# A change to a kernel

A Trainium2 kernel in Tile. Each change is traced through the code before it is run; then its result is given, and at the end why.

## The inputs

From the reference program:

~~~python
kernel_name = 'mk_gnn_resnorm_d1_gnn_r8_f15b8b'
def setup_inputs(seed: int=0):
    np.random.seed(seed)
    _w = jnp.asarray
    def _rec_inputs():
        import jax
        import jax.numpy as jnp
        _gk = jax.random.key(seed)
        x = -0.0002117 + 1 * jax.random.normal(jax.random.fold_in(_gk, 1), (6250, 256), jnp.float32)
        src = jax.random.randint(jax.random.fold_in(_gk, 2), (100000,), 0, 6250, jnp.int32)
        dst = jnp.minimum((6250 * jax.random.uniform(jax.random.fold_in(_gk, 3), (100000,)) ** 2.0).astype(jnp.int32), 49999)
        _o = jnp.argsort(dst, stable=True)
        src = src[_o]
        dst = dst[_o]
        return (x, src, dst)
    x, src, dst = _rec_inputs()
    def _L0_gnn_setup():
        import jax, jax.numpy as jnp
        import numpy as np
        N_NODES = 12500
        N_EDGES = 200000
        NFEAT, NHID, NCLASS = (256, 512, 256)
        def _init_params(key):
            ks = jax.random.split(key, 8)
            s = 0.02
            p = {'W1a': jax.random.normal(ks[0], (NFEAT, NHID), jnp.float32) * s, 'b1a': jnp.zeros((NHID,), jnp.float32), 'W1b': jax.random.normal(ks[1], (NHID, NHID), jnp.float32) * s, 'b1b': jnp.zeros((NHID,), jnp.float32), 'W2a': jax.random.normal(ks[2], (NHID, NHID), jnp.float32) * s, 'b2a': jnp.zeros((NHID,), jnp.float32), 'W2b': jax.random.normal(ks[3], (NHID, NCLASS), jnp.float32) * s, 'b2b': jnp.zeros((NCLASS,), jnp.float32), 'eps1': jnp.zeros((), jnp.float32), 'eps2': jnp.zeros((), jnp.float32)}
            return p
        def _gin_agg(h, src, dst, eps, n_nodes):
            agg = jax.ops.segment_sum(h[src], dst, num_segments=n_nodes)
            return (1.0 + eps) * h + agg
        key = jax.random.key(seed)
        kx, ke, kp = jax.random.split(key, 3)
        x = jax.random.normal(kx, (N_NODES, NFEAT), jnp.float32)
        edge_index = jax.random.randint(ke, (2, N_EDGES), 0, N_NODES, jnp.int64)
        inp = {'x': x, 'edge_index': edge_index}
        inp.update(_init_params(kp))
        return inp
    _L0_gnn_all = _L0_gnn_setup()
    _L0_gnn_in = {k: v for k, v in _L0_gnn_all.items() if k in ('W1a', 'b1a', 'W1b', 'b1b', 'W2a', 'b2a', 'W2b', 'b2b', 'eps1', 'eps2')}
    del _L0_gnn_all
    return {'x': x, 'src': src, 'dst': dst, 'L0_gnn_W1a': _L0_gnn_in['W1a'], 'L0_gnn_b1a': _L0_gnn_in['b1a'], 'L0_gnn_W1b': _L0_gnn_in['W1b'], 'L0_gnn_b1b': _L0_gnn_in['b1b'], 'L0_gnn_W2a': _L0_gnn_in['W2a'], 'L0_gnn_b2a': _L0_gnn_in['b2a'], 'L0_gnn_W2b': _L0_gnn_in['W2b'], 'L0_gnn_b2b': _L0_gnn_in['b2b'], 'L0_gnn_eps1': _L0_gnn_in['eps1'], 'L0_gnn_eps2': _L0_gnn_in['eps2']}
~~~

## The kernel

This version passes the check below. Parts that the changes do not touch are left out, as marked.

~~~python
import math
from contextlib import ExitStack
import concourse.bass as bass
import concourse.tile as tile
from concourse import mybir
from concourse.masks import make_identity
from concourse._compat import with_exitstack
F32 = mybir.dt.float32
I32 = mybir.dt.int32
AF = mybir.ActivationFunctionType
ALU = mybir.AluOpType
AX = mybir.AxisListType
P = 128
EPS_LN = 1e-5
GRP = 6
AHEAD = 20
HEAVY = 4
W = 10
RANGE = 4
PACE = 1.1
TILES = 4
SIGMAS = 6.5
NACC = 4
GGRP = 4
GAHEAD = 6
BLK = 512
def deviation(e, E):
    return SIGMAS * math.sqrt(max(e, 1) * max(1.0 - e / E, 0.0)) + 24
def counted(N, E):
    def node(e):
        return N * min((e + deviation(e, E)) / E, 1.0) ** 2
    def span(e, n):
        per = E * E / (2.0 * N * e)
        root = (SIGMAS + math.sqrt(SIGMAS * SIGMAS + 4 * n)) / 2
        return root * root / per + 2
    total = pairs = 0
    while node((total + GRP) * P) < HEAVY * P and span((total + GRP) * P, P) <= W:
        total += GRP
    while pairs + 2 <= total and span((pairs + 2) * P, 2 * P) <= W:
        pairs += 2
    return total, pairs
def places(N, E):
    step = GRP * P
    groups = -(-E // step)
    def node(e, side):
        return N * min(max((e + side * deviation(e, E)) / E, 0.0), 1.0) ** 2
    lo = [int(node(step * g, -1)) // P for g in range(groups)]
    hi = [min(int(node(step * g, 1)), N - 1) // P + 1 for g in range(groups)]
    return lo, hi
@with_exitstack
def tile_gin_residual_layernorm(
    ctx: ExitStack,
    tc: tile.TileContext,
    x: bass.AP,
# ... lines 55 to 67 left out
):
    nc = tc.nc
    N, D = x.shape
    E = src.shape[0]
    H = w1a.shape[1]
    KD, KH = D // P, H // P
    NT = -(-N // P)
    NCH = -(-E // P)
    lo, hi = places(N, E)
    NG = len(lo)
    NC, NC2 = counted(N, E)
    G0 = NC // GRP
    NCP = NG * GRP
    KM = max(h - l for l, h in zip(lo, hi)) + 1
    PAD = N
    ROWS = -(-(N + 1 + P) // P) * P
    const = ctx.enter_context(tc.tile_pool(name="const", bufs=1))
    dram = ctx.enter_context(tc.tile_pool(name="dram", bufs=1, space=bass.MemoryType.DRAM))
    h1 = dram.tile([N, H], F32, name="h1")
    srcs = const.tile([P, NCP], I32, name="srcs")
    dsti = const.tile([P, NCP], I32, name="dsti")
    dstf = const.tile([P, NCP], F32, name="dstf")
    slot = const.tile([P, NCP], F32, name="slot")
    nc.gpsimd.memset(srcs, 0)
    nc.gpsimd.memset(dsti, 0)
    ident = const.tile([P, P], F32, name="ident")
    make_identity(nc, ident)
    iota = const.tile([P, P], F32, name="iota")
    nc.gpsimd.iota(iota, pattern=[[1, P]], base=0, channel_multiplier=0,
                   allow_small_or_imprecise_dtypes=True)
    part = const.tile([P, 1], F32, name="part")
    nc.gpsimd.iota(part, pattern=[[0, 1]], base=0, channel_multiplier=1,
                   allow_small_or_imprecise_dtypes=True)
    first = const.tile([P, P], F32, name="first")
    nc.vector.memset(first, 0.0)
    nc.vector.memset(first[0:1, :], 1.0)
    ones = const.tile([P, 1], F32, name="ones")
    nc.vector.memset(ones, 1.0)
    lowest = const.tile([P, NG], F32, name="lowest")
    highest = const.tile([P, NG], F32, name="highest")
# ... lines 108 to 115 left out
    mask = const.tile([P, KM, NG], F32, name="mask")
    flag = const.tile([1, 1], I32, name="flag")
    near = const.tile([P, NC], F32, name="near")
    start = const.tile([1, NC], I32, name="start")
    with tc.tile_pool(name="prep", bufs=2) as prep, tc.tile_pool(
        name="prepp", bufs=2, space=bass.MemoryType.PSUM
    ) as prepp:
        full = E // P
        rest = E - full * P
        for a, to in ((dst, dsti), (src, srcs)):
            for c0 in range(0, NCH, P):
                m = min(P, NCH - c0)
                raw = prep.tile([P, P], I32, tag="raw", name="raw", bufs=4)
# ... lines 129 to 142 left out
                rawf = prep.tile([P, P], F32, tag="rawf", name="rawf", bufs=4)
                nc.vector.tensor_copy(rawf[:m], raw[:m])
                tp = prepp.tile([P, P], F32, tag="tp", name="tp")
# ... lines 146 to 148 left out
        sloti = prep.tile([P, NCP], I32, tag="sloti", name="sloti", bufs=1)
# ... lines 150 to 155 left out
        bp = prepp.tile([P, NG], F32, tag="bp", name="bp", bufs=1)
# ... lines 157 to 159 left out
        base = prep.tile([P, NG], F32, tag="base", name="base", bufs=1)
        nc.vector.tensor_copy(base, bp)
        basei = prep.tile([P, NG], I32, tag="basei", name="basei", bufs=1)
        nc.vector.tensor_copy(basei, base)
        tb = prep.tile([P, NG], I32, tag="tb", name="tb", bufs=1)
        nc.vector.tensor_scalar(tb, basei, 7, None, op0=ALU.arith_shift_right)
        wb = prep.tile([P, NG], I32, tag="wb", name="wb", bufs=1)
        nc.vector.tensor_scalar(wb, basei, P - 1, None, op0=ALU.bitwise_and)
        own = prep.tile([P, NG], F32, tag="own", name="own", bufs=1)
        nc.vector.scalar_tensor_tensor(own, wb, part, tb, op0=ALU.is_gt, op1=ALU.add)
# ... lines 170 to 172 left out
        diff = prep.tile([P, NG, GRP], F32, tag="diff", name="diff", bufs=1)
# ... lines 174 to 182 left out
        bad = prep.tile([P, 7], F32, tag="bad", name="bad", bufs=1)
        worst = prep.tile([P, 7], F32, tag="worst", name="worst", bufs=1)
        nc.vector.tensor_reduce(worst[:, 0:1], flat, axis=AX.X, op=ALU.max)
        nc.vector.tensor_reduce(worst[:, 1:2], flat, axis=AX.X, op=ALU.min)
        room = prep.tile([P, 2, NG], F32, tag="room", name="room", bufs=1)
# ... lines 188 to 192 left out
        cp = prepp.tile([P, NC], F32, tag="cp", name="cp", bufs=1)
# ... lines 194 to 206 left out
        nc.vector.tensor_reduce(worst[:, 6:7], dstf[:, :NC], axis=AX.X, op=ALU.max)
        nc.vector.tensor_scalar(bad[:, 4:5], worst[:, 4:5], float(W - 1), None, op0=ALU.is_gt)
        nc.vector.tensor_scalar(bad[:, 5:6], worst[:, 5:6], 0.0, None, op0=ALU.is_lt)
        nc.vector.tensor_scalar(
            bad[:, 6:7], worst[:, 6:7], float(HEAVY * P - 1), None, op0=ALU.is_gt
        )
        fp = prepp.tile([1, 7], F32, tag="fp", name="fp", bufs=1)
        nc.tensor.matmul(fp, ones, bad, start=True, stop=True)
        fsum = prep.tile([1, 1], F32, tag="fsum", name="fsum", bufs=1)
        nc.vector.tensor_reduce(fsum, fp, axis=AX.X, op=ALU.add)
        nc.vector.tensor_copy(flag, fsum)
    e1 = const.tile([P, 2], F32, name="e1")
    nc.scalar.dma_start(e1[:, 0:1], eps1.partition_broadcast(P))
    nc.scalar.dma_start(e1[:, 1:2], eps2.partition_broadcast(P))
    nc.vector.tensor_scalar(e1, e1, 1.0, None, op0=ALU.add)
    def weight(w, kk, width, name):
        t = const.tile([P, kk, width], F32, name=name)
        nc.scalar.dma_start(t, w.rearrange("(k p) f -> p k f", p=P))
        return t
    w1a_s = weight(w1a, KD, H, "w1a_s")
    w1b_s = weight(w1b, KH, H, "w1b_s")
    w2a_s = weight(w2a, KH, H, "w2a_s")
    w2b_s = weight(w2b, KH, D, "w2b_s")
    b1a_s = const.tile([P, KH], F32, name="b1a_s")
    b2a_s = const.tile([P, KH], F32, name="b2a_s")
    with nc.allow_non_contiguous_dma(reason="biases, one value per partition"):
        nc.scalar.dma_start(b1a_s, b1a.rearrange("(k p) -> p k", p=P))
        nc.scalar.dma_start(b2a_s, b2a.rearrange("(k p) -> p k", p=P))
    b1b_s = const.tile([P, H], F32, name="b1b_s")
    b2b_s = const.tile([P, D], F32, name="b2b_s")
    nc.scalar.dma_start(b1b_s, b1b.partition_broadcast(P))
    nc.scalar.dma_start(b2b_s, b2b.partition_broadcast(P))
    lneps = const.tile([P, 1], F32, name="lneps")
    nc.vector.memset(lneps, EPS_LN)
    def rows(t):
        return min(P, N - t * P)
    def norm(pool, y, m, r):
        st = pool.tile([P, 6], F32, tag="st", name="st", bufs=3)
        nc.vector.bn_stats(st[:m], y[:m])
        mv = pool.tile([P, 2], F32, tag="mv", name="mv", bufs=3)
        nc.vector.bn_aggr(mv[:m], st[:m])
        sd = pool.tile([P, 1], F32, tag="sd", name="sd", bufs=3)
        nc.scalar.activation(sd[:m], mv[:m, 1:2], AF.Sqrt, bias=lneps[:m])
        rs = pool.tile([P, 1], F32, tag="rs", name="rs", bufs=3)
        nc.vector.reciprocal(rs[:m], sd[:m])
        o = pool.tile([P, D], F32, tag="o", name="o", bufs=3)
        nc.vector.tensor_scalar(
            o[:m], y[:m], mv[:m, 0:1], rs[:m], op0=ALU.subtract, op1=ALU.mult
        )
        nc.sync.dma_start(out[r : r + m, :], o[:m])
    def ordered(ctx):
        psum = ctx.enter_context(tc.tile_pool(name="psum", bufs=2, space=bass.MemoryType.PSUM))
        odram = ctx.enter_context(
            tc.tile_pool(name="odram", bufs=1, space=bass.MemoryType.DRAM)
        )
        ctx.enter_context(tc.manual_schedule())
        iop = psum.tile([P, P], F32, tag="iop", name="iop", bufs=1)
        nc.vector.tensor_copy(iop, iota)
        order = list(range(G0, NG))
        chunks = [c for g in order for c in range(g * GRP, min((g + 1) * GRP, NCH))]
        NGC = len(chunks)
        place = {c: i for i, c in enumerate(chunks)}
        first_use, last_use = {}, {}
        for k, g in enumerate(order):
            for t in range(lo[g], min(hi[g], NT - 1) + 1):
                first_use.setdefault(t, k)
                last_use[t] = k
        heavy = list(range(HEAVY))
        apart = [t for t in heavy if t not in last_use]
        ts = sorted(last_use, key=last_use.get)
        tail = [t for t in ts if last_use[t] == len(order) - 1]
        ts = [t for t in ts if t not in tail]
        blocks = [sorted(apart)] if apart else []
        blocks += [sorted(ts[i : i + TILES]) for i in range(0, len(ts), TILES)]
        blocks.append(sorted(tail))
        ranges = [range(k, min(k + RANGE, NT)) for k in range(0, NT, RANGE)]
        counts = odram.tile([len(ranges), HEAVY, P, RANGE * P], F32, name="counts")
        def layer(number, ctx, table, width, scale, wa, ba, wb, wide, finish):
            kk = width // P
            edge = ctx.enter_context(tc.tile_pool(name=f"edge{number}", bufs=3))
            dense = ctx.enter_context(tc.tile_pool(name=f"dense{number}", bufs=2))
            acc = {}
            gathered = {}
            sels = {}
            left = {t: (len(ranges) if t < HEAVY else 0) for t in range(NT)}
            def seed(t):
                m = rows(t)
                a = edge.tile([P, width], F32, tag="acc", name="acc", bufs=16)
                if m < P:
                    nc.vector.memset(a, 0.0)
                nc.sync.dma_start(a[:m], table[t * P : t * P + m, :])
                nc.scalar.activation(a[:m], a[:m], AF.Copy, scale=scale[:m])
                acc[t] = a
            def gather(i):
                if i >= NGC:
                    return
                c = chunks[i]
                g = edge.tile([P, width], F32, tag="g", name="g", bufs=AHEAD + 2)
                nc.gpsimd.indirect_dma_start(
                    out=g, out_offset=None, in_=table,
                    in_offset=bass.IndirectOffsetOnAxis(ap=srcs[:, c : c + 1], axis=0),
                )
                gathered[c] = g
            def select(g):
                c0 = g * GRP
                n = min(GRP, NCH - c0)
                sel = edge.tile([P, GRP, P], F32, tag="sel", name="sel", bufs=4)
                nc.vector.tensor_tensor(
                    sel[:, :n, :], iop.unsqueeze(1).to_broadcast([P, n, P]),
                    slot[:, c0 : c0 + n].unsqueeze(2).to_broadcast([P, n, P]), op=ALU.is_equal,
                )
                sels[g] = sel
            def block(ts):
                nb = sum(rows(t) for t in ts)
                zt = dense.tile([P, kk, TILES * P], F32, tag="zt", name="zt")
                for i, t in enumerate(ts):
                    m = rows(t)
                    pt = psum.tile([P, kk, P], F32, tag="mm", name="pt", bufs=4)
                    a = acc.pop(t)
                    for k in range(kk):
                        nc.tensor.transpose(
                            pt[:, k, :m], a[:m, k * P : (k + 1) * P], ident[:m, :m]
                        )
                    nc.scalar.copy(zt[:, :, i * P : i * P + m], pt[:, :, :m])
                    yield 0.11 * kk
                ht = dense.tile([P, KH, TILES * P], F32, tag="ht", name="ht")
                for f in range(KH):
                    ph = psum.tile([P, TILES * P], F32, tag="mm", name="ph", bufs=4)
                    for k in range(kk):
                        nc.tensor.matmul(
                            ph[:, :nb], wa[:, k, f * P : (f + 1) * P], zt[:, k, :nb],
                            start=(k == 0), stop=(k == kk - 1),
                        )
                    nc.scalar.activation(ht[:, f, :nb], ph[:, :nb], AF.Relu, bias=ba[:, f : f + 1])
                    yield 0.00167 * kk * nb
                for i, t in enumerate(ts):
                    m = rows(t)
                    po = psum.tile([P, wide], F32, tag="mm", name="po", bufs=4)
                    for f in range(KH):
                        nc.tensor.matmul(
                            po[:m], ht[:, f, i * P : i * P + m], wb[:, f, :],
                            start=(f == 0), stop=(f == KH - 1),
                        )
                    finish(dense, t, m, po)
                    yield 0.00167 * KH * wide
            def products(table_of):
                for r, ks in enumerate(ranges):
                    n = len(ks)
                    xr = dense.tile([P, RANGE, width], F32, tag="xr", name="xr")
                    whole = min(n, N // P - ks[0])
                    if whole:
                        nc.sync.dma_start(
                            xr[:, :whole, :],
                            table[ks[0] * P : (ks[0] + whole) * P, :].rearrange(
                                "(k p) d -> p k d", p=P
                            ),
                        )
                    if whole < n:
                        k = ks[-1]
                        nc.sync.dma_start(xr[: rows(k), whole, :], table[k * P : N, :])
                    for t in heavy:
                        cf = dense.tile([P, RANGE, P], F32, tag="cf", name="cf", bufs=3)
                        table_of(cf, r, ks, t)
                        pm = psum.tile([P, width], F32, tag="pm", name="pm", bufs=3)
                        for i, k in enumerate(ks):
                            m = rows(k)
                            nc.tensor.matmul(
                                pm, cf[:m, i, :], xr[:m, i, :], start=(i == 0), stop=(i == n - 1)
                            )
                        nc.vector.tensor_tensor(acc[t], pm, acc[t], op=ALU.add)
                        left[t] -= 1
                        yield 0.00167 * n * width
            def load_counts(cf, r, ks, t):
                nc.sync.dma_start(
                    cf[:, : len(ks), :].rearrange("p k j -> p (k j)"),
                    counts[r, t, :, : len(ks) * P],
                )
            def counting():
                room = HEAVY * P + W
                at = edge.tile([P, NT, room], mybir.dt.uint16, tag="at", name="at", bufs=1)
                for k in range(0, NT, 7):
                    nc.vector.memset(at[:, k : k + 7, :], 0)
                    yield 1.0
                F16 = mybir.dt.float16
                wide = edge.tile([P, NT * W], F16, tag="wide", name="wide", bufs=1)
                nc.gpsimd.iota(wide, pattern=[[1, NT * W]], base=0, channel_multiplier=0,
                               allow_small_or_imprecise_dtypes=True)
                si = edge.tile([P, NC], I32, tag="si", name="si", bufs=2)
                nc.vector.tensor_scalar(si, srcs[:, :NC], P - 1, None, op0=ALU.bitwise_and)
                low = edge.tile([P, NC], F32, tag="low", name="low", bufs=1)
                nc.vector.tensor_copy(low, si)
                si = edge.tile([P, NC], I32, tag="si", name="si", bufs=2)
                nc.vector.tensor_scalar(si, srcs[:, :NC], 7, None, op0=ALU.arith_shift_right)
                place = edge.tile([P, NC], F32, tag="place", name="place", bufs=1)
                nc.vector.tensor_copy(place, si)
                nc.vector.scalar_tensor_tensor(
                    place, place, float(W), near, op0=ALU.mult, op1=ALU.add
                )
                yield 3.0
                todo = [(c, 2) for c in range(0, NC2, 2)] + [(c, 1) for c in range(NC2, NC)]
                ready = []
                sums = []
                def make(c, n):
                    pair = []
                    for i in range(c, c + n):
                        a = edge.tile([P, P], F16, tag="ca", name="ca", bufs=6)
                        nc.vector.tensor_scalar(
                            a, wide[:, :P], low[:, i : i + 1], None, op0=ALU.is_equal
                        )
                        b = edge.tile([P, NT * W], F16, tag="cb", name="cb", bufs=6)
                        nc.vector.tensor_scalar(
                            b, wide, place[:, i : i + 1], None, op0=ALU.is_equal
                        )
                        pair.append((a, b))
                    ready.append((c, pair))
                def add():
                    c, pc = sums.pop(0)
                    v = nc.values_load(
                        start[0:1, c : c + 1], engines=[mybir.EngineType.DVE],
                        min_val=0, max_val=HEAVY * P - 1,
                        skip_runtime_bounds_check_because="this path is taken only if destinations"
                        " of counted edges lie below HEAVY * P",
                    )
                    to = at[:, :, bass.ds(v, W)]
                    nc.vector.tensor_tensor(
                        to, pc.rearrange("p (k w) -> p k w", w=W), to, op=ALU.add
                    )
                make(*todo.pop(0))
                while ready:
                    if todo:
                        make(*todo.pop(0))
                    c, pair = ready.pop(0)
                    pc = psum.tile([P, NT * W], F32, tag="mm", name="pc", bufs=4)
                    for i, (a, b) in enumerate(pair):
                        nc.tensor.matmul(pc, a, b, start=(i == 0), stop=(i == len(pair) - 1))
                    if sums:
                        add()
                    sums.append((c, pc))
                    yield 0.5 * len(pair)
                add()
                def convert(cf, r, ks, t):
                    n = len(ks)
                    nc.scalar.copy(
                        cf[:, :n, :], at[:, ks[0] : ks[0] + n, t * P : (t + 1) * P]
                    )
                    nc.sync.dma_start(
                        counts[r, t, :, : n * P], cf[:, :n, :].rearrange("p k j -> p (k j)")
                    )
                yield from products(convert)
            todo = []
            credit = 0.0
            def pump(amount):
                nonlocal credit
                credit = min(credit + amount, 2.5)
                while todo and credit > 0:
                    try:
                        credit -= next(todo[0])
                    except StopIteration:
                        todo.pop(0)
            unseeded = sorted((t for t in first_use if t >= HEAVY), key=first_use.get)
            waiting = list(blocks)
            for i in range(min(AHEAD, NGC)):
                gather(i)
            for t in heavy:
                seed(t)
            select(order[0])
            select(order[1])
            work = 0.00167 * N * (kk + wide / P) * KH + 0.11 * kk * NT + 0.00167 * HEAVY * NT * width
            if number == 1:
                work += 3.0 + 0.5 * NC
            rate = PACE * work / NGC
            aside = counting() if number == 1 else products(load_counts)
            todo.append(aside)
            for k, g in enumerate(order):
                while unseeded and first_use[unseeded[0]] <= k + 3:
                    seed(unseeded.pop(0))
                if k + 2 < len(order):
                    select(order[k + 2])
                c0 = g * GRP
                cs = range(c0, min(c0 + GRP, NCH))
                pm = psum.tile([P, width], F32, tag="pm", name="pm", bufs=3)
                sel = sels.pop(g)
                for i, c in enumerate(cs):
                    gather(place[c] + AHEAD)
                    nc.tensor.matmul(
                        pm, sel[:, c - c0, :], gathered.pop(c),
                        start=(i == 0), stop=(i == len(cs) - 1),
                    )
                    if i < len(cs) - 1:
                        pump(rate)
                for t in range(lo[g], min(hi[g], NT - 1) + 1):
                    nc.vector.scalar_tensor_tensor(
                        acc[t], pm, mask[:, t - lo[g], g : g + 1], acc[t],
                        op0=ALU.mult, op1=ALU.add,
                    )
                for b in list(waiting):
                    if all(last_use.get(t, -1) <= k and not left[t] for t in b):
                        todo.insert(len(todo) - (aside in todo), block(b))
                        waiting.remove(b)
                pump(rate)
            while todo or waiting:
                pump(1.0)
                for b in list(waiting):
                    if not any(left[t] for t in b):
                        todo.append(block(b))
                        waiting.remove(b)
        def finish1(dense, t, m, po):
            y = dense.tile([P, H], F32, tag="h1t", name="h1t")
            nc.vector.tensor_tensor(y[:m], po[:m], b1b_s[:m], op=ALU.add)
            h = dense.tile([P, H], F32, tag="h1r", name="h1r", bufs=3)
            nc.scalar.activation(h[:m], y[:m], AF.Relu)
            nc.scalar.dma_start(h1[t * P : t * P + m, :], h[:m])
        def finish2(dense, t, m, po):
            r = dense.tile([P, D], F32, tag="r", name="r", bufs=3)
            nc.sync.dma_start(r[:m], x[t * P : t * P + m, :])
            y = dense.tile([P, D], F32, tag="y", name="y", bufs=3)
            nc.vector.tensor_tensor(y[:m], po[:m], b2b_s[:m], op=ALU.add)
            nc.vector.tensor_tensor(y[:m], y[:m], r[:m], op=ALU.add)
            norm(dense, y, m, t * P)
        with ExitStack() as inner:
            layer(1, inner, x, D, e1[:, 0:1], w1a_s, b1a_s, w1b_s, H, finish1)
        with ExitStack() as inner:
            layer(2, inner, h1[:, :], H, e1[:, 1:2], w2a_s, b2a_s, w2b_s, D, finish2)
    def general(ctx):
        gdram = ctx.enter_context(
            tc.tile_pool(name="gdram", bufs=1, space=bass.MemoryType.DRAM)
        )
        edge = ctx.enter_context(tc.tile_pool(name="gedge", bufs=3))
        dense = ctx.enter_context(tc.tile_pool(name="gdense", bufs=2))
        psum = ctx.enter_context(tc.tile_pool(name="gpsum", bufs=2, space=bass.MemoryType.PSUM))
        acc1 = [gdram.tile([ROWS, D], F32, name=f"acc1_{k}") for k in range(NACC)]
        acc2 = [gdram.tile([ROWS, H], F32, name=f"acc2_{k}") for k in range(NACC)]
        before = edge.tile([P, P], F32, name="before", bufs=1)
# ... lines 540 to 544 left out
        spare = edge.tile([P, 1], F32, name="spare", bufs=1)
        nc.vector.tensor_scalar(spare, part, float(N + 1), None, op0=ALU.add)
        to = edge.tile([P, NCP], F32, name="to", bufs=1)
        nc.vector.tensor_scalar(to, dstf, float(PAD), None, op0=ALU.min)
        nc.gpsimd.affine_select(
            out=to[:, full:], in_=to[:, full:], pattern=[[-P, NCP - full]],
            compare_op=ALU.is_ge, fill=float(PAD), base=E - 1 - full * P, channel_multiplier=-1,
        )
        move = edge.tile([P, NCP], F32, name="move", bufs=1)
        nc.vector.tensor_scalar(move, to, -1.0, spare, op0=ALU.mult, op1=ALU.add)
        add_to = edge.tile([P, NCP], I32, name="add_to", bufs=1)
        zeros = edge.tile([P, 1600], F32, name="zeros", bufs=1)
        nc.vector.memset(zeros, 0.0)
        def zero(acc, width):
            flat = acc.rearrange("(p r) d -> p (r d)", p=P)
            total = ROWS // P * width
            for o in range(0, total, 1600):
                n = min(1600, total - o)
                nc.scalar.dma_start(flat[:, o : o + n], zeros[:, :n])
        def zero_spare(acc, width):
            n = ROWS - N
            for r in range(0, n, P):
                m = min(P, n - r)
                nc.scalar.dma_start(acc[N + r : N + r + m, :], zeros[:m, :width])
# ... lines 569 to 571 left out
        for t in range(NT):
            m = rows(t)
            r = dense.tile([P, D], F32, tag="r", name="r", bufs=3)
            nc.sync.dma_start(r[:m], x[t * P : t * P + m, :])
            s = dense.tile([P, D], F32, tag="seed1", name="seed1", bufs=3)
# ... lines 577 to 581 left out
        def aggregate(table, width, accs, find_rows):
            gathered = {}
            def gather(c):
                g = edge.tile([P, width], F32, tag="g", name="g", bufs=GAHEAD + 2)
                nc.gpsimd.indirect_dma_start(
                    out=g, out_offset=None, in_=table,
                    in_offset=bass.IndirectOffsetOnAxis(ap=srcs[:, c : c + 1], axis=0),
                )
                gathered[c] = g
            for c in range(min(GAHEAD, NCH)):
                gather(c)
            for c0 in range(0, NCH, GGRP):
                n = min(GGRP, NCH - c0)
                cs = slice(c0, c0 + n)
                pt = psum.tile([P, GGRP, P], F32, tag="pt", name="pt")
# ... lines 597 to 600 left out
                sel = edge.tile([P, GGRP, P], F32, tag="sel", name="sel")
# ... lines 602 to 605 left out
                if find_rows:
                    earlier = edge.tile([P, GGRP], F32, tag="earlier", name="earlier")
                    for i in range(n):
                        scr = edge.tile([P, P], F32, tag="scr", name="scr")
# ... lines 610 to 613 left out
                    off = edge.tile([P, GGRP], F32, tag="off", name="off")
# ... lines 615 to 618 left out
                for i in range(n):
# ... lines 620 to 622 left out
                    ps = psum.tile([P, width], F32, tag="pm", name="pm")
                    nc.tensor.matmul(ps, sel[:, i, :], gathered.pop(c), start=True, stop=True)
                    m = edge.tile([P, width], F32, tag="m", name="m", bufs=6)
# ... lines 626 to 631 left out
        def mlp(accs, width, wa, ba, wb, wide, finish):
            kk = width // P
            for n0 in range(0, N, BLK):
                nb = min(BLK, N - n0)
                zt = dense.tile([P, kk, BLK], F32, tag="zt", name="zt")
                for o in range(0, nb, P):
                    m = min(P, nb - o)
                    parts = []
                    for a in accs:
                        p = dense.tile([P, width], F32, tag="part", name="part", bufs=NACC + 2)
# ... lines 642 to 645 left out
                    pt = psum.tile([P, kk, P], F32, tag="pt", name="pt")
# ... lines 647 to 651 left out
                ht = dense.tile([P, KH, BLK], F32, tag="ht", name="ht")
                for f in range(KH):
                    ph = psum.tile([P, BLK], F32, tag="ph", name="ph")
# ... lines 655 to 660 left out
                for o in range(0, nb, P):
                    m = min(P, nb - o)
                    po = psum.tile([P, wide], F32, tag="po", name="po")
# ... lines 664 to 669 left out
        def finish1(r, m, po):
            t = dense.tile([P, H], F32, tag="h1t", name="h1t")
            nc.vector.tensor_tensor(t[:m], po[:m], b1b_s[:m], op=ALU.add)
            h = dense.tile([P, H], F32, tag="h1r", name="h1r")
            nc.scalar.activation(h[:m], t[:m], AF.Relu)
            nc.scalar.dma_start(h1[r : r + m, :], h[:m])
            s = dense.tile([P, H], F32, tag="seed2", name="seed2")
            nc.vector.tensor_scalar(s[:m], h[:m], e1[:m, 1:2], None, op0=ALU.mult)
            nc.scalar.dma_start(acc2[0][r : r + m, :], s[:m])
        def finish2(r, m, po):
            res = dense.tile([P, D], F32, tag="r", name="r", bufs=3)
            nc.sync.dma_start(res[:m], x[r : r + m, :])
            y = dense.tile([P, D], F32, tag="y", name="y", bufs=3)
            nc.vector.tensor_tensor(y[:m], po[:m], b2b_s[:m], op=ALU.add)
            nc.vector.tensor_tensor(y[:m], y[:m], res[:m], op=ALU.add)
            norm(dense, y, m, r)
# ... lines 686 to 696 left out
_INS = ['x', 'src', 'dst', 'L0_gnn_W1a', 'L0_gnn_b1a', 'L0_gnn_W1b', 'L0_gnn_b1b', 'L0_gnn_W2a',
        'L0_gnn_b2a', 'L0_gnn_W2b', 'L0_gnn_b2b', 'L0_gnn_eps1', 'L0_gnn_eps2']
_OUTS = [((6250, 256), 'float32')]
def kernel(**inputs):
# ... lines 701 to 707 left out
    for name in _INS:
        a = _np.ascontiguousarray(inputs[name])
        arrays[f"in_{name}_dram"] = a
        args.append(nc.dram_tensor(f"in_{name}_dram", a.shape, _mybir.dt.from_np(a.dtype), kind="ExternalInput").ap())
    for i, (shape, dtype) in enumerate(_OUTS):
        dt = _mybir.dt.from_np(_np.dtype(dtype))
        args.append(nc.dram_tensor(f"out_{i}_dram", shape, dt, kind="ExternalOutput").ap())
# ... lines 715 to 720 left out
~~~

## The check

Each version is built for the chip and then run in the instruction-level simulator with its race detector on. The run must end, and the outputs must be finite and agree with the reference within bounds. A version can fail by a data race, a semaphore race, a deadlock, NaN or inf, wrong values, a read of memory that it has not written, or a refusal by the build. The simulator fills memory that was never written with NaN and refuses most reads of bytes that still belong to an earlier tile. Tile gives a tile its slot at its first write; tiles of one tag take their slots in the order in which the code first writes them, while other ready work may be reordered; a deadlock over slots is found when the kernel is built.

## Change 1, to the kernel above

~~~diff
--- before.py
+++ after.py
@@ -18,6 +18,7 @@
 W = 10
 RANGE = 4
 PACE = 1.1
+ACCS = 16
 TILES = 4
 SIGMAS = 6.5
 NACC = 4
@@ -39,6 +40,9 @@
     while pairs + 2 <= total and span((pairs + 2) * P, 2 * P) <= W:
         pairs += 2
     return total, pairs
+def settled(N, E, chunk):
+    e = chunk * P
+    return int(N * max((e - deviation(e, E)) / E, 0.0) ** 2)
 def places(N, E):
     step = GRP * P
     groups = -(-E // step)
@@ -281,7 +285,7 @@
         blocks.append(sorted(tail))
         ranges = [range(k, min(k + RANGE, NT)) for k in range(0, NT, RANGE)]
         counts = odram.tile([len(ranges), HEAVY, P, RANGE * P], F32, name="counts")
-        def layer(number, ctx, table, width, scale, wa, ba, wb, wide, finish):
+        def layer(number, ctx, table, width, scale, wa, ba, wb, wide, prepare, finish, conclude):
             kk = width // P
             edge = ctx.enter_context(tc.tile_pool(name=f"edge{number}", bufs=3))
             dense = ctx.enter_context(tc.tile_pool(name=f"dense{number}", bufs=2))
@@ -291,7 +295,9 @@
             left = {t: (len(ranges) if t < HEAVY else 0) for t in range(NT)}
             def seed(t):
                 m = rows(t)
-                a = edge.tile([P, width], F32, tag="acc", name="acc", bufs=16)
+                while len(acc) >= ACCS:
+                    pump(1.0)
+                a = edge.tile([P, width], F32, tag="acc", name="acc", bufs=ACCS)
                 if m < P:
                     nc.vector.memset(a, 0.0)
                 nc.sync.dma_start(a[:m], table[t * P : t * P + m, :])
@@ -310,7 +316,7 @@
             def select(g):
                 c0 = g * GRP
                 n = min(GRP, NCH - c0)
-                sel = edge.tile([P, GRP, P], F32, tag="sel", name="sel", bufs=4)
+                sel = edge.tile([P, GRP, P], F32, tag="sel", name="sel")
                 nc.vector.tensor_tensor(
                     sel[:, :n, :], iop.unsqueeze(1).to_broadcast([P, n, P]),
                     slot[:, c0 : c0 + n].unsqueeze(2).to_broadcast([P, n, P]), op=ALU.is_equal,
@@ -318,10 +324,11 @@
                 sels[g] = sel
             def block(ts):
                 nb = sum(rows(t) for t in ts)
+                early = prepare(dense, ts)
                 zt = dense.tile([P, kk, TILES * P], F32, tag="zt", name="zt")
                 for i, t in enumerate(ts):
                     m = rows(t)
-                    pt = psum.tile([P, kk, P], F32, tag="mm", name="pt", bufs=4)
+                    pt = psum.tile([P, kk, P], F32, tag="mm", name="pt", bufs=3)
                     a = acc.pop(t)
                     for k in range(kk):
                         nc.tensor.transpose(
@@ -331,7 +338,7 @@
                     yield 0.11 * kk
                 ht = dense.tile([P, KH, TILES * P], F32, tag="ht", name="ht")
                 for f in range(KH):
-                    ph = psum.tile([P, TILES * P], F32, tag="mm", name="ph", bufs=4)
+                    ph = psum.tile([P, TILES * P], F32, tag="mm", name="ph", bufs=3)
                     for k in range(kk):
                         nc.tensor.matmul(
                             ph[:, :nb], wa[:, k, f * P : (f + 1) * P], zt[:, k, :nb],
@@ -341,41 +348,55 @@
                     yield 0.00167 * kk * nb
                 for i, t in enumerate(ts):
                     m = rows(t)
-                    po = psum.tile([P, wide], F32, tag="mm", name="po", bufs=4)
+                    po = psum.tile([P, wide], F32, tag="mm", name="po", bufs=3)
                     for f in range(KH):
                         nc.tensor.matmul(
                             po[:m], ht[:, f, i * P : i * P + m], wb[:, f, :],
                             start=(f == 0), stop=(f == KH - 1),
                         )
-                    finish(dense, t, m, po)
+                    finish(dense, t, m, po, i, early)
                     yield 0.00167 * KH * wide
-            def products(table_of):
-                for r, ks in enumerate(ranges):
+                yield from conclude(dense, ts, early)
+            def products(turns, table_of):
+                loaded = {}
+                factors = []
+                def load(i):
+                    r, t = turns[i]
+                    ks = ranges[r]
                     n = len(ks)
-                    xr = dense.tile([P, RANGE, width], F32, tag="xr", name="xr")
-                    whole = min(n, N // P - ks[0])
-                    if whole:
-                        nc.sync.dma_start(
-                            xr[:, :whole, :],
-                            table[ks[0] * P : (ks[0] + whole) * P, :].rearrange(
-                                "(k p) d -> p k d", p=P
-                            ),
-                        )
-                    if whole < n:
-                        k = ks[-1]
-                        nc.sync.dma_start(xr[: rows(k), whole, :], table[k * P : N, :])
-                    for t in heavy:
-                        cf = dense.tile([P, RANGE, P], F32, tag="cf", name="cf", bufs=3)
-                        table_of(cf, r, ks, t)
-                        pm = psum.tile([P, width], F32, tag="pm", name="pm", bufs=3)
-                        for i, k in enumerate(ks):
-                            m = rows(k)
-                            nc.tensor.matmul(
-                                pm, cf[:m, i, :], xr[:m, i, :], start=(i == 0), stop=(i == n - 1)
+                    if (i == 0 or turns[i - 1][0] != r):
+                        xr = dense.tile([P, RANGE, width], F32, tag="xr", name="xr", bufs=4 - number)
+                        whole = min(n, N // P - ks[0])
+                        if whole:
+                            nc.sync.dma_start(
+                                xr[:, :whole, :],
+                                table[ks[0] * P : (ks[0] + whole) * P, :].rearrange(
+                                    "(k p) d -> p k d", p=P
+                                ),
                             )
-                        nc.vector.tensor_tensor(acc[t], pm, acc[t], op=ALU.add)
-                        left[t] -= 1
-                        yield 0.00167 * n * width
+                        if whole < n:
+                            k = ks[-1]
+                            nc.sync.dma_start(xr[: rows(k), whole, :], table[k * P : N, :])
+                        loaded[0] = xr
+                    cf = dense.tile([P, RANGE, P], F32, tag="cf", name="cf", bufs=4)
+                    table_of(cf, r, ks, t)
+                    factors.append((loaded[0], cf))
+                load(0)
+                for i, (r, t) in enumerate(turns):
+                    if i + 1 < len(turns):
+                        load(i + 1)
+                    xr, cf = factors.pop(0)
+                    ks = ranges[r]
+                    pm = psum.tile([P, width], F32, tag="pm", name="pm", bufs=3)
+                    for j, k in enumerate(ks):
+                        m = rows(k)
+                        nc.tensor.matmul(
+                            pm, cf[:m, j, :], xr[:m, j, :],
+                            start=(j == 0), stop=(j == len(ks) - 1),
+                        )
+                    nc.vector.tensor_tensor(acc[t], pm, acc[t], op=ALU.add)
+                    left[t] -= 1
+                    yield 0.00167 * len(ks) * width
             def load_counts(cf, r, ks, t):
                 nc.sync.dma_start(
                     cf[:, : len(ks), :].rearrange("p k j -> p (k j)"),
@@ -404,6 +425,12 @@
                 )
                 yield 3.0
                 todo = [(c, 2) for c in range(0, NC2, 2)] + [(c, 1) for c in range(NC2, NC)]
+                end = {}
+                for t in heavy:
+                    end[t] = next(
+                        (i for i, (c, n) in enumerate(todo)
+                         if settled(N, E, c + n) >= (t + 1) * P), len(todo) - 1
+                    )
                 ready = []
                 sums = []
                 def make(c, n):
@@ -431,19 +458,6 @@
                     nc.vector.tensor_tensor(
                         to, pc.rearrange("p (k w) -> p k w", w=W), to, op=ALU.add
                     )
-                make(*todo.pop(0))
-                while ready:
-                    if todo:
-                        make(*todo.pop(0))
-                    c, pair = ready.pop(0)
-                    pc = psum.tile([P, NT * W], F32, tag="mm", name="pc", bufs=4)
-                    for i, (a, b) in enumerate(pair):
-                        nc.tensor.matmul(pc, a, b, start=(i == 0), stop=(i == len(pair) - 1))
-                    if sums:
-                        add()
-                    sums.append((c, pc))
-                    yield 0.5 * len(pair)
-                add()
                 def convert(cf, r, ks, t):
                     n = len(ks)
                     nc.scalar.copy(
@@ -452,7 +466,37 @@
                     nc.sync.dma_start(
                         counts[r, t, :, : n * P], cf[:, :n, :].rearrange("p k j -> p (k j)")
                     )
-                yield from products(convert)
+                def step():
+                    if todo:
+                        make(*todo.pop(0))
+                    c, pair = ready.pop(0)
+                    if sums:
+                        add()
+                    pc = psum.tile([P, NT * W], F32, tag="pc", name="pc", bufs=1)
+                    for i, (a, b) in enumerate(pair):
+                        nc.tensor.matmul(pc, a, b, start=(i == 0), stop=(i == len(pair) - 1))
+                    sums.append((c, pc))
+                total = len(todo)
+                make(*todo.pop(0))
+                steps = 0
+                product = iter(())
+                for t in heavy:
+                    n = end[t] + 1 - steps
+                    for i in range(n):
+                        step()
+                        steps += 1
+                        yield 0.5 + 0.2 * (steps < end[0])
+                        for _ in range((i + 1) * len(ranges) // n - i * len(ranges) // n):
+                            yield next(product, 0.0)
+                    yield from product
+                    if steps == total:
+                        while sums:
+                            add()
+                    else:
+                        step()
+                        steps += 1
+                    product = products([(r, t) for r in range(len(ranges))], convert)
+                yield from product
             todo = []
             credit = 0.0
             def pump(amount):
@@ -473,11 +517,18 @@
             select(order[1])
             work = 0.00167 * N * (kk + wide / P) * KH + 0.11 * kk * NT + 0.00167 * HEAVY * NT * width
             if number == 1:
-                work += 3.0 + 0.5 * NC
+                work += 10.0 + 0.5 * (NC2 / 2 + NC - NC2)
             rate = PACE * work / NGC
-            aside = counting() if number == 1 else products(load_counts)
+            by_range = [(r, t) for r in range(len(ranges)) for t in heavy]
+            aside = counting() if number == 1 else products(by_range, load_counts)
             todo.append(aside)
+            if number == 2:
+                for _ in range(4):
+                    pump(2.5)
             for k, g in enumerate(order):
+                if k == len(order) - 1:
+                    while todo:
+                        pump(1.0)
                 while unseeded and first_use[unseeded[0]] <= k + 3:
                     seed(unseeded.pop(0))
                 if k + 2 < len(order):
@@ -500,7 +551,7 @@
                         op0=ALU.mult, op1=ALU.add,
                     )
                 for b in list(waiting):
-                    if all(last_use.get(t, -1) <= k and not left[t] for t in b):
+                    if all(last_use.get(t, -1) < k and not left[t] for t in b):
                         todo.insert(len(todo) - (aside in todo), block(b))
                         waiting.remove(b)
                 pump(rate)
@@ -510,23 +561,54 @@
                     if not any(left[t] for t in b):
                         todo.append(block(b))
                         waiting.remove(b)
-        def finish1(dense, t, m, po):
+        def prepare1(dense, ts):
+            return None
+        def finish1(dense, t, m, po, i, early):
             y = dense.tile([P, H], F32, tag="h1t", name="h1t")
             nc.vector.tensor_tensor(y[:m], po[:m], b1b_s[:m], op=ALU.add)
-            h = dense.tile([P, H], F32, tag="h1r", name="h1r", bufs=3)
+            h = dense.tile([P, H], F32, tag="h1r", name="h1r")
             nc.scalar.activation(h[:m], y[:m], AF.Relu)
             nc.scalar.dma_start(h1[t * P : t * P + m, :], h[:m])
-        def finish2(dense, t, m, po):
-            r = dense.tile([P, D], F32, tag="r", name="r", bufs=3)
-            nc.sync.dma_start(r[:m], x[t * P : t * P + m, :])
-            y = dense.tile([P, D], F32, tag="y", name="y", bufs=3)
-            nc.vector.tensor_tensor(y[:m], po[:m], b2b_s[:m], op=ALU.add)
-            nc.vector.tensor_tensor(y[:m], y[:m], r[:m], op=ALU.add)
-            norm(dense, y, m, t * P)
+        def conclude1(dense, ts, early):
+            return iter(())
+        def prepare2(dense, ts):
+            ys = []
+            for t in ts:
+                r = dense.tile([P, D], F32, tag="r", name="r", bufs=2 * TILES)
+                nc.sync.dma_start(r[: rows(t)], x[t * P : t * P + rows(t), :])
+                ys.append(r)
+            mv = dense.tile([P, TILES, 2], F32, tag="mv", name="mv")
+            if any(rows(t) < P for t in ts):
+                nc.vector.memset(mv, 0.0)
+            return ys, mv
+        def finish2(dense, t, m, po, i, early):
+            ys, mv = early
+            y = ys[i]
+            nc.vector.tensor_tensor(y[:m], po[:m], y[:m], op=ALU.add)
+            nc.vector.tensor_tensor(y[:m], y[:m], b2b_s[:m], op=ALU.add)
+            st = dense.tile([P, 6], F32, tag="st", name="st", bufs=3)
+            nc.vector.bn_stats(st[:m], y[:m])
+            nc.vector.bn_aggr(mv[:m, i, :], st[:m])
+        def conclude2(dense, ts, early):
+            ys, mv = early
+            n = len(ts)
+            sd = dense.tile([P, TILES], F32, tag="sd", name="sd")
+            nc.scalar.activation(sd[:, :n], mv[:, :n, 1], AF.Sqrt, bias=lneps)
+            yield 0.5
+            rs = dense.tile([P, TILES], F32, tag="rs", name="rs")
+            nc.vector.reciprocal(rs[:, :n], sd[:, :n])
+            for i, t in enumerate(ts):
+                m = rows(t)
+                o = dense.tile([P, D], F32, tag="o", name="o", bufs=3)
+                nc.vector.tensor_scalar(
+                    o[:m], ys[i][:m], mv[:m, i, 0:1], rs[:m, i : i + 1],
+                    op0=ALU.subtract, op1=ALU.mult,
+                )
+                nc.sync.dma_start(out[t * P : t * P + m, :], o[:m])
         with ExitStack() as inner:
-            layer(1, inner, x, D, e1[:, 0:1], w1a_s, b1a_s, w1b_s, H, finish1)
+            layer(1, inner, x, D, e1[:, 0:1], w1a_s, b1a_s, w1b_s, H, prepare1, finish1, conclude1)
         with ExitStack() as inner:
-            layer(2, inner, h1[:, :], H, e1[:, 1:2], w2a_s, b2a_s, w2b_s, D, finish2)
+            layer(2, inner, h1[:, :], H, e1[:, 1:2], w2a_s, b2a_s, w2b_s, D, prepare2, finish2, conclude2)
     def general(ctx):
         gdram = ctx.enter_context(
             tc.tile_pool(name="gdram", bufs=1, space=bass.MemoryType.DRAM)
~~~

### Trace

1. Hunks in order.
 - `ACCS = 16` and `settled`: Python numbers.
 - `seed`: a pump loop before tag `acc` is taken.
 - `sel`: 4 slots become the pool's 3.
 - `block`: `prepare` and `conclude`; tag `mm` goes from 4 to 3 PSUM banks.
 - `products`: a turn list, loads one turn ahead, `xr` at `4 - number` slots, `cf` 3 to 4.
 - `counting`: `end`, `step`, a `pc` tag with one bank, products interleaved with counting.
 - Loop: new `work`, four early pumps in layer 2, a drain at the last group, `< k` instead of `<= k`.
 - `finish2` split into `prepare2`/`finish2`/`conclude2`; tag `r` with 8 slots, `mv`, `sd`, `rs` per block; `h1r` 3 to 2.

2. Sizes. E=100000, N=6250, so NT=49, NCH=782, NG=131, NCP=786, and 13 ranges, the last holding tile 48 alone (106 rows). In `counted`, 27648 edges give 28591 after the deviation, under 28622, so NC=216; the pair span ends at 16699 edges, so NC2=130. `todo` in `counting` has 65 pairs and 86 singles, 151 entries. G0=36.

3. PSUM: `iop` 1, `mm` 3, `pm` 3, `pc` 1, which is 8 banks. `pc` is 490 fp32 = 1960 B, one bank; `pt` in layer 2 is 4*128 fp32, one bank. It fits exactly.

4. SBUF, layer 1, near the limit, in bytes with 32 B rounding. Const: four index tables 12672, three [P,P] 1536, `lowest`/`highest` 1088, `mask` with KM=4 (twice the deviation peaks near 171 nodes, so h-l is at most 3) 2112, `near`/`start` 1728, weights 24576, wide biases 3072, small ones about 224: 47008. Edge: `acc` 16384, `g` 22528, `sel` 9216, `at` 51168, `wide` 992, `si`/`low`/`place` 3456, `ca` 1536, `cb` 5952: 111232. Dense: `zt` 8192, `ht` 16384, `xr` 12288, `cf` 8192, `h1t` 4096, `h1r` 4096: 53248. Sum 211488 against about 208 KiB. The change adds 1024 net (+4096 `xr`, +2048 `cf`, -3072 `sel`, -2048 `h1r`). Lines 108 to 115 are left out, so const may be slightly larger; the printed lines fit by about 1,300.
 Layer 2: `acc` 32768, `g` 45056, `sel` 9216, dense near 68900, about 203000 in all. It fits.

5. `sel` with 3 slots: does `select(order[k + 2])` find one? Before it, k and k+1 are live; group k-1's matmuls were all issued in the previous trip. Three live at most, and three slots.

6. `products` slots. `load(i + 1)` comes before turn i's matmuls, so two `cf` and at most two `xr` are live. Layer 1 turns change r every time: 3 `xr` slots. Layer 2 changes r every fourth turn: 2 slots, and the tile two ranges back has had all matmuls issued. In range 12, `whole = min(1, 48-48)` = 0, so `xr[:106, 0, :]` is written and `xr[:m, j, :]` reads the same rows. `factors` pairs each `cf` with its own `xr`.

7. `pc` with one bank: could a matmul need the bank before its reader is issued? In `step`, `if sums: add()` precedes the new `pc`, and `add` pops the only entry. The DVE read is therefore issued before the next write, and Tile orders them. `ready` is never empty at `pop`, since `make` runs one ahead of 151 steps.

8. Does product t read `at` before all its counts are added? The thresholds from `settled`: t=0 needs e-dev at least 14311, reached at c+n=118, entry 58; t=1 at 165, entry 99; t=2 at 201, entry 135; t=3 is never reached, so entry 150.
 - t=0: n=59, steps=59, one sum outstanding. The extra `step()` adds it before making a new one; steps=60.
 - t=1: n=100-60=40, steps=100, then 101, with product 0 spread over the 40 trips (13 turns by the floor differences).
 - t=2: n=136-101=35, then 137. t=3: n=14, steps=151=total, and `while sums: add()` empties.
 `product = products(...)` is lazy, so `convert` first reads after that. All entries through `end[t]` are in.

9. May a later entry touch a tile's columns after conversion? Sorted destinations past edge e are at least `settled(e)` by the 6.5-sigma bound, so later windows should start at (t+1)*128 or above. How `start` is formed is left out; `near` relative to it lies within W by the flag tests. The remaining ordering question is ACT reading `at` while DVE updates `at[:, :, bass.ds(v, W)]`: it is one tile, whose accesses Tile tracks, and the real columns are disjoint.

10. The seed loop `while len(acc) >= ACCS: pump(1.0)`: could `todo` be empty there and the loop never end? With empty `todo`, finished blocks are gone. Live tiles run from the one holding node-(k-1) to the one after node+(k+3): four groups near e=75000 are 288 nodes plus 171 of deviation, 459, at most 6 tiles. An incomplete block holds up to 3 more, the heavy tiles 4: 13. That is below 16, so whenever 16 are live a block is in `todo`, and pumping pops one. `pump` is defined before the first `seed(t)` call, and no generator calls `seed`, so there is no re-entry.

11. `pm` has 3 slots and the group's `pm` stays open during `pump(rate)`. A product in layer 1 costs 1.7, in layer 2 3.4; five inner pumps of roughly 0.5 to 0.7 permit about two products within a group. Each product reads its own bank out by DVE before yielding. The seed pumps and the drain `while todo: pump(1.0)` come before the group's `pm`. No cycle.

12. End of loop. The drain at the last group finishes `aside`, so `left` is zero. Non-tail blocks all have last use below the last k, so `< k` admits them there; the tail (tile 48) enters by the closing `while`. In layer 2 the early pumps run three products after `seed` of the heavy tiles; `counts` and `h1` are DRAM tiles with tracked writers.

13. `prepare2`: `r` holds up to 4 tiles per block and blocks run one after another from `todo[0]`; 8 slots suffice. `finish2` writes `mv[:m, i, :]`; `conclude2` reads `mv[:, :n, 1]` over 128 partitions. For tile 48 rows 106 to 127 would be unwritten, but `nc.vector.memset(mv, 0.0)` runs for that block, giving sqrt(1e-5), finite. Other blocks write every row. `ys[i][:m]`, `rs[:m, i : i + 1]` and `mv[:m, i, 0:1]` are written earlier. `tensor_tensor(y, po, y)` has one PSUM input, which the Trainium skill allows VectorE. The sum is only reordered.

14. Weighing. No fault was reached. The riskiest access is the early `convert` of `at`, closed by `if sums: add()` inside the extra `step()` and by the `settled` threshold; second is the SBUF sum, with about 1,300 B spare before left-out const lines. The forecast is a pass, with a space refusal or a tracking gap on `at` as the residue.

Verdict before the run: it passes the check (chance of passing: 83 in 100).

### Result

The version passed the check. It also gave the right result on a Trainium2 chip.

## Why change 1 passed

A near version deadlocked:

~~~text
DeadlockException: Deadlock detected!
Tile acc_3544 (needed by I-3545, InstDMACopy from kernel.py::298) is waiting for a slot of tag 'acc' (without tag= or offset=, a tile's tag is its name) of pool 'edge1' (bufs=14); all of that tag's slots are held by acc_1168, acc_1607, acc_2118, acc_2413, acc_2736, acc_3032, acc_3328, acc_472, acc_475, acc_478, acc_481, acc_488, acc_491, acc_603.
[cut]
~~~

From that version to this one (the hunks that bear on the fault; 11 others are left out):

~~~diff
--- before.py
+++ after.py
@@ -19,4 +19,5 @@
 RANGE = 4
 PACE = 1.1
+ACCS = 16
 TILES = 4
 SIGMAS = 6.5
@@ -293,5 +296,7 @@
             def seed(t):
                 m = rows(t)
-                a = edge.tile([P, width], F32, tag="acc", name="acc", bufs=14)
+                while len(acc) >= ACCS:
+                    pump(1.0)
+                a = edge.tile([P, width], F32, tag="acc", name="acc", bufs=ACCS)
                 if m < P:
                     nc.vector.memset(a, 0.0)
~~~

The tightest place is the `acc` tag. `apart` takes tiles 0 to 2, but `lo` of the first ordered group is 3 (node 445), so tile 3 heads block [3, 4, 5, 6]. That block waits for `left[3]`, the last product set of `counting`. Block [0, 1, 2] waits likewise for `left[2]`, the third set, which by this version's yields ends near 158 units of work; 162 pumps at 0.84 have given about 136 by the trip of group 63. Until that set ends, seven accumulators, tiles 0 to 6, stay held.

By the code's formulas, tile 14 is first used in group 66, so `first_use[unseeded[0]] <= k + 3` seeds it in the trip of group 63. Tile 10's last use is group 63 itself, so block [7, 8, 9, 10] is not yet queued. Tiles 0 to 13 are then all live: 14.

The near version had `bufs=14` and no pump loop. Its message lists 14 holders and a fifteenth tile whose DMA waits. Their id spacing (four, two, one, seven more) likely makes them tiles 0 to 13. Their releases come from transposes that the code writes later, and `tc.manual_schedule()` holds each engine to the written order, so no slot can free.

The rule, from the message and the settled build behaviour, is that under `tc.manual_schedule()`, where each engine keeps the written order, a first write needs a slot whose holders' last readers do not wait, directly or through other engines, for it or for what is written after it on its engine. `bufs=ACCS` with 16 covers this peak. `while len(acc) >= ACCS:` guards beyond it, since `acc.pop(t)` is followed by all that tile's transposes before a yield.

The trace in hindsight. Step 10 decided it, with a wrong count. "4: 13" omits tiles 4, 5 and 6, tied to tile 3's block: four heavy plus those three plus tiles 7 to 13 is 14 before tile 14's seed and 15 after it, as the near run's 14 holders agree. The conclusion below 16 still stands.

Step 11, "roughly 0.5 to 0.7": `rate` is about 0.84 in layer 1 and 0.85 in layer 2 (430.6 and 439.7, times 1.1, over 566 chunks). Each product still reads its bank before yielding, so nothing changes.

Steps 4 and 9 leaned on left-out lines; the result settles the space sum and the tracking of `at` for these inputs.

To carry over. When a change alters when accumulators are retired, count the tiles live at each new seed, including those held because their block shares one late tile, and compare with the tag's slots.
